# MoE block input: the transpose of gathered token rows moved from TensorE and ScalarE to transposing DMAs on the sync queue, plus an initial fill of the bias rows

A Trainium2 kernel in raw Bass for eight cores, reviewed for correctness before it was run.

## The reference

~~~python
import numpy as np
import jax
import jax.numpy as jnp
def _softmax(x, axis=-1):
    return jax.nn.softmax(x, axis=axis)
def _gelu(x):
    return jax.nn.gelu(x, approximate=True)
def _silu(x):
    return jax.nn.silu(x)
def _sigmoid(x):
    return jax.nn.sigmoid(x)
def _layernorm(x, axis=-1, eps=1e-5):
    m = jnp.mean(x, axis=axis, keepdims=True)
    v = jnp.var(x, axis=axis, keepdims=True)
    return (x - m) / jnp.sqrt(v + eps)
def _scatter_add(tgt, idx, src, axis=0):
    return tgt.at[idx].add(src)
def _segment_sum(src, seg, n):
    return jax.ops.segment_sum(src, seg, n)
kernel_name = 'mk_prb_d1_jaxref_1024_9a9a9c'
def setup_inputs(seed: int = 0):
    np.random.seed(seed)
    _w = jnp.asarray
    def _L0_attn_setup():
        import jax, jax.numpy as jnp
        import numpy as np
        DIM = 1024
        NUM_HEADS = 16
        HEAD_DIM = DIM // NUM_HEADS
        SCALE = HEAD_DIM ** (-0.5)
        WINDOW = 256
        EXT = WINDOW // 2
        B, N = (4, 4096)
        def _local_attention(x, w_qkv, b_qkv, w_proj, b_proj):
            b, n, c = x.shape
            h, hd, w, e = (NUM_HEADS, HEAD_DIM, WINDOW, EXT)
            g = n // w
            kw_len = w + 2 * e
            qkv = (x @ w_qkv.T + b_qkv).reshape(b, n, 3, h, hd).transpose(2, 0, 3, 1, 4)
            q, k, v = (qkv[0], qkv[1], qkv[2])
            qw = q.reshape(b, h, g, w, hd)
            kp = jnp.pad(k, ((0, 0), (0, 0), (e, e), (0, 0)))
            vp = jnp.pad(v, ((0, 0), (0, 0), (e, e), (0, 0)))
            idx = jnp.arange(g)[:, None] * w + jnp.arange(kw_len)[None, :]
            kw = kp[:, :, idx]
            vw = vp[:, :, idx]
            dots = jnp.einsum('bhgqd,bhgkd->bhgqk', qw, kw) * SCALE
            pos = idx - e
            valid = (pos >= 0) & (pos < n)
            dots = jnp.where(valid[None, None, :, None, :], dots, -jnp.inf)
            attn = jax.nn.softmax(dots, axis=-1)
            out = jnp.einsum('bhgqk,bhgkd->bhgqd', attn, vw)
            out = out.reshape(b, h, n, hd).transpose(0, 2, 1, 3).reshape(b, n, c)
            return out @ w_proj.T + b_proj
        key = jax.random.key(seed)
        ks = jax.random.split(key, 5)
        x = jax.random.normal(ks[0], (B, N, DIM), dtype=jnp.float32)
        w_qkv = jax.random.normal(ks[1], (3 * DIM, DIM), dtype=jnp.float32) * 0.02
        b_qkv = jnp.zeros((3 * DIM,), dtype=jnp.float32)
        w_proj = jax.random.normal(ks[2], (DIM, DIM), dtype=jnp.float32) * 0.02
        b_proj = jnp.zeros((DIM,), dtype=jnp.float32)
        return {'x': x, 'w_qkv': w_qkv, 'b_qkv': b_qkv, 'w_proj': w_proj, 'b_proj': b_proj}
    _L0_attn_in = _L0_attn_setup()
    def _L0_ffn_setup():
        import jax, jax.numpy as jnp
        import numpy as np
        E, TOP_K, D, H = (8, 2, 1024, 2048)
        B, S = (2, 2048)
        key = jax.random.key(seed)
        ks = jax.random.split(key, 10)
        s = 0.02
        return {'x': jax.random.normal(ks[0], (B, S, D), dtype=jnp.float32), 'gate_w': jax.random.normal(ks[1], (E, D), dtype=jnp.float32) * s, 'gate_b': jnp.zeros((E,), dtype=jnp.float32), 'w0': jax.random.normal(ks[2], (E, H, D), dtype=jnp.float32) * s, 'b0': jnp.zeros((E, H), dtype=jnp.float32), 'w1': jax.random.normal(ks[3], (E, H, D), dtype=jnp.float32) * s, 'b1': jnp.zeros((E, H), dtype=jnp.float32), 'w2': jax.random.normal(ks[4], (E, D, H), dtype=jnp.float32) * s, 'b2': jnp.zeros((E, D), dtype=jnp.float32)}
    _L0_ffn_in = _L0_ffn_setup()
    _d = {
        "L0_attn_x": _L0_attn_in["x"],
        "L0_attn_w_qkv": _L0_attn_in["w_qkv"],
        "L0_attn_b_qkv": _L0_attn_in["b_qkv"],
        "L0_attn_w_proj": _L0_attn_in["w_proj"],
        "L0_attn_b_proj": _L0_attn_in["b_proj"],
        "L0_ffn_gate_w": _L0_ffn_in["gate_w"],
        "L0_ffn_gate_b": _L0_ffn_in["gate_b"],
        "L0_ffn_w0": _L0_ffn_in["w0"],
        "L0_ffn_b0": _L0_ffn_in["b0"],
        "L0_ffn_w1": _L0_ffn_in["w1"],
        "L0_ffn_b1": _L0_ffn_in["b1"],
        "L0_ffn_w2": _L0_ffn_in["w2"],
        "L0_ffn_b2": _L0_ffn_in["b2"],
    }
    _x0 = _d["L0_attn_x"]
    _d["L0_attn_x"] = jax.random.normal(jax.random.fold_in(jax.random.key(seed), 1), (8, 2048, 1024), dtype=_x0.dtype)
    del _x0
    return _d
def reference(L0_attn_x, L0_attn_w_qkv, L0_attn_b_qkv, L0_attn_w_proj, L0_attn_b_proj, L0_ffn_gate_w, L0_ffn_gate_b, L0_ffn_w0, L0_ffn_b0, L0_ffn_w1, L0_ffn_b1, L0_ffn_w2, L0_ffn_b2):
    def _L0_attn_ref(x, w_qkv, b_qkv, w_proj, b_proj):
        import jax, jax.numpy as jnp
        import numpy as np
        DIM = 1024
        NUM_HEADS = 16
        HEAD_DIM = DIM // NUM_HEADS
        SCALE = HEAD_DIM ** (-0.5)
        WINDOW = 256
        EXT = WINDOW // 2
        B, N = (4, 4096)
        def _local_attention(x, w_qkv, b_qkv, w_proj, b_proj):
            b, n, c = x.shape
            h, hd, w, e = (NUM_HEADS, HEAD_DIM, WINDOW, EXT)
            g = n // w
            kw_len = w + 2 * e
            qkv = (x @ w_qkv.T + b_qkv).reshape(b, n, 3, h, hd).transpose(2, 0, 3, 1, 4)
            q, k, v = (qkv[0], qkv[1], qkv[2])
            qw = q.reshape(b, h, g, w, hd)
            kp = jnp.pad(k, ((0, 0), (0, 0), (e, e), (0, 0)))
            vp = jnp.pad(v, ((0, 0), (0, 0), (e, e), (0, 0)))
            idx = jnp.arange(g)[:, None] * w + jnp.arange(kw_len)[None, :]
            kw = kp[:, :, idx]
            vw = vp[:, :, idx]
            dots = jnp.einsum('bhgqd,bhgkd->bhgqk', qw, kw) * SCALE
            pos = idx - e
            valid = (pos >= 0) & (pos < n)
            dots = jnp.where(valid[None, None, :, None, :], dots, -jnp.inf)
            attn = jax.nn.softmax(dots, axis=-1)
            out = jnp.einsum('bhgqk,bhgkd->bhgqd', attn, vw)
            out = out.reshape(b, h, n, hd).transpose(0, 2, 1, 3).reshape(b, n, c)
            return out @ w_proj.T + b_proj
        return _local_attention(x, w_qkv, b_qkv, w_proj, b_proj)
    def _L0_ffn_ref(x, gate_w, gate_b, w0, b0, w1, b1, w2, b2):
        import jax, jax.numpy as jnp
        import numpy as np
        E, TOP_K, D, H = (8, 2, 1024, 2048)
        B, S = (2, 2048)
        Bn, Sq, Dv = x.shape
        xt = x.reshape(-1, Dv)
        logits = xt @ gate_w.T + gate_b
        top_v, top_i = jax.lax.top_k(logits, TOP_K)
        h0 = jnp.einsum('td,ehd->eth', xt, w0) + b0[:, None, :]
        h1 = jnp.einsum('td,ehd->eth', xt, w1) + b1[:, None, :]
        act = h0 * jax.nn.silu(h1)
        out_all = jnp.einsum('eth,edh->etd', act, w2) + b2[:, None, :]
        out_te = jnp.transpose(out_all, (1, 0, 2))
        sel = jnp.take_along_axis(out_te, top_i[:, :, None], axis=1)
        w = jax.nn.softmax(top_v, axis=-1)[:, :, None]
        out = (w * sel).sum(axis=1)
        return out.reshape(Bn, Sq, Dv)
    x = L0_attn_x
    xn = _layernorm(x, axis=-1)
    x = x + _L0_attn_ref(xn, L0_attn_w_qkv, L0_attn_b_qkv, L0_attn_w_proj, L0_attn_b_proj) + _L0_ffn_ref(xn, L0_ffn_gate_w, L0_ffn_gate_b, L0_ffn_w0, L0_ffn_b0, L0_ffn_w1, L0_ffn_b1, L0_ffn_w2, L0_ffn_b2)
    return x
~~~

## The kernel before

This version passed the check below.

Parts that the change does not touch are left out, as marked.

~~~python
import numpy as np
from contextlib import ExitStack
import concourse.bass as bass
import concourse.mybir as mybir
from concourse.bass_utils import run_bass_kernel_spmd
F32 = mybir.dt.float32
BF16 = mybir.dt.bfloat16
I32 = mybir.dt.int32
U8 = mybir.dt.uint8
AF = mybir.ActivationFunctionType
ALU = mybir.AluOpType
AX = mybir.AxisListType
D = 1024
T = 2048
NH = 16
WIN = 256
NG = T // WIN
NE = 8
HF = 2048
NKT = D // 128
NTT = T // 128
NB = 39
NU = 4
TOUT = T + 128
EXP_SHIFT = -10.0
KB = 1024
A_BYTES = 128 * 8192 * 4
B_BYTES = 128 * 4096 * 4
C_BYTES = 1024 * 4
SKIP = -4
LAG = [1, 2]
LG_AT = [4, 6, 10, 12]
P0 = 0
A_HOME = [67, 83, 99, 115, 11, 27, 147]
B_HOME = [51, 59, 131, 139, 43]
C_HOME = [163, 167, 171, 175]
R_GB = 0
R_DESC = 8
R_THR = 16
R_TOK = 32
R_BLK = 64
R_IOTA = 102
R_EIDX = 142
R_PMOD = 150
R_PIDX = 151
R_I128 = 152
R_FILL = 280
R_HI = 281
R_LO = 282
R_TE = 283
NF = 29
F_A, F_B, F_ROW = 16, 23, 28
SRC = [[(16, 17), (18, 19), (20, 21), (22,)],
       [(23, 24), (25,), (26,), (27,)]]
R_LEN = R_TE + NF * NE
def build_program():
    nc = bass.Bass("TRN2", target_bir_lowering=False)
    x_in = nc.dram_tensor("x", [T, D], F32, kind="ExternalInput")
    wqk_in = nc.dram_tensor("wqk", [4, 128, 4096], F32, kind="ExternalInput")
    wv_in = nc.dram_tensor("wv", [2, 128, 4096], F32, kind="ExternalInput")
    wp_in = nc.dram_tensor("wp", [128, 8192], F32, kind="ExternalInput")
    gt_in = nc.dram_tensor("gt", [128, NKT * 32], F32, kind="ExternalInput")
    xt_in = nc.dram_tensor("xt", [4, 128, NKT * 512], F32, kind="ExternalInput")
    w01_in = nc.dram_tensor("w01", [32 * A_BYTES // 4], F32, kind="ExternalInput")
    w2_in = nc.dram_tensor("w2", [32 * B_BYTES // 4], F32, kind="ExternalInput")
    hb_in = nc.dram_tensor("hb", [32 * C_BYTES // 4], F32, kind="ExternalInput")
    bqk_in = nc.dram_tensor("bqk", [128, 16], F32, kind="ExternalInput")
    bv_in = nc.dram_tensor("bv", [1, D], F32, kind="ExternalInput")
    bproj_in = nc.dram_tensor("bproj", [D], F32, kind="ExternalInput")
    b2_in = nc.dram_tensor("b2", [NE, D], F32, kind="ExternalInput")
    ident_in = nc.dram_tensor("ident", [128, 128], F32, kind="ExternalInput")
    tri_in = nc.dram_tensor("tri", [128, 128], F32, kind="ExternalInput")
    rc_in = nc.dram_tensor("rc", [128, R_LEN], F32, kind="ExternalInput")
    zero_in = nc.dram_tensor("zero", [128, D], F32, kind="ExternalInput")
    out_hbm = nc.dram_tensor("out", [TOUT, D], F32, kind="ExternalOutput")
    xn_hbm = nc.dram_tensor("xn_rows", [TOUT, D], BF16)
    tab_hbm = nc.dram_tensor("blocktab", [NB, NF], I32)
    stack = ExitStack()
    USABLE = 212800
    arena = nc.alloc_sbuf_tensor("arena", [128, USABLE], U8)
# ... lines 81 to 83 left out
    o = 0
    ident = sb("ident_s", [128, 128], BF16, o); o += 256
    tri = sb("tri_s", [128, 128], BF16, o); o += 256
    ones = sb("ones_s", [128, 128], BF16, o); o += 256
# ... lines 88 to 99 left out
    tokw = sb("tokw", [128, 80], I32, o); o += 320
    brow = sb("brow", [128, 1024], F32, o)
    b2w = sb("b2w", [64, D], BF16, o); o += 2048
    gt = sb("gt_s", [128, NKT * 32], F32, o)
    gc = sb("gc_s", [128, NKT * 32], F32, o + 1024)
    gm = sb("gm_s", [128, 32], F32, o + 2048)
    ones32 = sb("ones32", [128, 128], F32, o + 2176)
    fold = sb("fold", [128, 8], F32, o + 2688)
    rt = [sb(f"rt{i}", [128, WIN], F32, (o + 3200 + 31) // 32 * 32 + 1024 * i) for i in range(2)]
    o += 2048
    tab = sb("tab", [1, NB * NF], I32, o); o += NB * NF * 4
    assert o <= 11 * KB, o
    xnT = sb("xnT", [128, NKT, T], BF16, 11 * KB)
    wp = sb("wp_s", [128, 8192], BF16, 11 * KB)
    AOT = [sb(f"AOT{i}", [128, 8 * WIN], BF16, (27 + 4 * i) * KB) for i in range(2)]
    expb = [sb(f"expb{i}", [128, 1024], BF16, (35 + 2 * i) * KB) for i in range(4)]
    cb = [sb(f"cb{k}", [128, 1024], F32, C_HOME[k] * KB) for k in range(NU)]
    wT = sb("wT", [64, T], BF16, 47 * KB)
    wring = [sb(f"wring{i}", [128, 4096], BF16, (43 + 8 * i) * KB) for i in range(3)]
    xT = [sb(f"xT{i}", [128, NKT * 512], F32, (67 + 16 * i) * KB) for i in range(2)]
    qT = sb("qT", [128, NG, 8, WIN], BF16, 99 * KB)
    kT = sb("kT", [128, NTT, 8, 128], BF16, 131 * KB)
    V = sb("V", [128, NTT, D], BF16, 163 * KB)
# ... lines 123 to 197 left out
    assert ro <= 99 * KB, ro
    xgT = [sb(f"xgT{i}", [128, NKT, 128], BF16, (179 + 2 * i) * KB) for i in range(2)]
    t1 = sb("t1", [128, 512], F32, 183 * KB)
    t0 = sb("t0", [128, 512], F32, 185 * KB)
    sil = sb("sil", [128, 512], BF16, 187 * KB)
    act = [sb(f"act{i}", [128, 512], BF16, (188 + i) * KB) for i in range(2)]
    actT = [sb(f"actT{i}", [128, 512], BF16, (190 + i) * KB) for i in range(2)]
    xg = [sb("xg0", [128, D], BF16, 203 * KB), sb("xg1", [128, D], BF16, 205 * KB),
          sb("xg2", [128, D], BF16, 192 * KB)]
    yb = [sb(f"yb{i}", [128, D], F32, (195 + 4 * i) * KB) for i in range(2)]
    pq = [nc.alloc_psum_tensor(f"pq{i}", [128, 1024], F32) for i in range(4)]
    pb = [pq[i // 2][:, (i % 2) * 512:(i % 2) * 512 + 512] for i in range(8)]
    def sem(name):
        return stack.enter_context(nc.semaphore(name))
# ... lines 212 to 215 left out
    d_b2 = sem("d_b2")
    d_xa = [sem(f"d_xa{i}") for i in range(4)]
    d_xst = [sem(f"d_xst{i}") for i in range(4)]
    d_pad = sem("d_pad")
    d_gt = sem("d_gt")
    d_tri = sem("d_tri")
    d_wr = [sem(f"d_wr{i}") for i in range(3)]
    d_xt = [sem(f"d_xt{i}") for i in range(2)]
    d_xp = [sem(f"d_xp{i}") for i in range(2)]
    d_z = [sem(f"d_z{i}") for i in range(2)]
    d_wp = sem("d_wp")
    d_tabs = sem("d_tabs")
    d_tab = sem("d_tab")
    d_A0 = [sem(f"d_Ai{k}") for k in range(NU)]
    d_B0 = [sem(f"d_Bi{k}") for k in range(NU)]
    d_C0 = [sem(f"d_Ci{k}") for k in range(NU)]
    d_Ap = [[[sem(f"d_Ap{k}_{y}_{m}") for m in range(LAG[y] + 1)] for y in range(2)] for k in range(3)]
    d_Bp = [[sem(f"d_Bp{y}_{m}") for m in range(LAG[y] + 1)] for y in range(2)]
    d_Aj = [sem(f"d_Aj{p}") for p in range(2)]
    d_Bj = [[sem(f"d_Bj{k}_{p}") for p in range(2)] for k in range(3)]
    d_row = [sem(f"d_row{p}") for p in range(2)]
    cb_done = sem("cb_done")
    d_xg = [sem(f"d_xg{i}") for i in range(3)]
    d_sc = sem("d_sc")
    set_done = sem("set_done")
    var_done = sem("var_done")
    sd_done = sem("sd_done")
    r_done = sem("r_done")
    xn_done = sem("xn_done")
    xt_mm = sem("xt_mm")
    xt_ev = sem("xt_ev")
    bias_done = sem("bias_done")
    qk_mm = sem("qk_mm")
    qk_ev = sem("qk_ev")
    v_mm = sem("v_mm")
    v_ev = sem("v_ev")
    gsum_mm = sem("gsum_mm")
    gc_done = sem("gc_done")
    lgr_mm = sem("lgr_mm")
    lgr_ev = sem("lgr_ev")
    lgt_mm = sem("lgt_mm")
    msk_done = sem("msk_done")
    pfx_mm = sem("pfx_mm")
    wr_rdy = sem("wr_rdy")
    wt_mm = sem("wt_mm")
    wt_ev = sem("wt_ev")
    ex_done = sem("ex_done")
    oh_rdy = sem("oh_rdy")
    slot_mm = sem("slot_mm")
    tok_rdy = sem("tok_rdy")
    tab_rdy = sem("tab_rdy")
    dots_mm = sem("dots_mm")
    exp_done = sem("exp_done")
    av_mm = sem("av_mm")
    av_ev = sem("av_ev")
    proj_mm = sem("proj_mm")
    z_done = sem("z_done")
    x_mm = sem("x_mm")
    x_ev = sem("x_ev")
    h1_mm = sem("h1_mm")
    h0_mm = sem("h0_mm")
    d1_ev = sem("d1_ev")
    d2_ev = sem("d2_ev")
    d3_ev = sem("d3_ev")
    sil_done = sem("sil_done")
    t_mm = sem("t_mm")
    t_ev = sem("t_ev")
    y_mm = sem("y_mm")
    y_ev = sem("y_ev")
    def klist(g):
        return [kt for kt in range(2 * g - 1, 2 * g + 3) if 0 <= kt < NTT]
    HALVES = [(g, hp, i, klist(g)[2 * i:2 * i + 2])
              for g in range(NG) for hp in range(8) for i in range(2)]
    def RV(reg, hi, lo=0):
        return bass.RuntimeValue.of_register_unchecked(
            reg, min_val=lo, max_val=hi, guaranteed_mod_val=0, out_of_modulus=4)
    def dyn(reg, nbytes):
        at = RV(reg, base + USABLE - nbytes, base)
# ... lines 294 to 300 left out
    def tensor_program(t):
# ... lines 302 to 317 left out
        for n in range(32):
# ... lines 319 to 332 left out
            if n == 27:
# ... lines 334 to 339 left out
                for tt in range(NTT):
                    mm = t.transpose(pb[7].bitcast(BF16)[0:64, tt % 8 * 128:tt % 8 * 128 + 128],
                                     WR(wrow)[:, tt, :], ident[:])
                    if tt == 7:
                        mm.then_inc(wt_mm, 1)
                        t.wait_ge(wt_ev, 1)
                mm.then_inc(wt_mm, 1)
        for u in range(8 * NG + 1):
            for i in range(2):
                n = 2 * u + i
# ... lines 350 to 362 left out
            for i in range(2):
                m = 2 * u - 2 + i
                if m >= 0:
# ... lines 366 to 368 left out
                    t.wait_ge(exp_done, m + 1)
                    if i == 0 and u >= 3:
                        t.wait_ge(av_ev, u - 2)
                    for j, kt in enumerate(kl):
                        first = i == 0 and j == 0
                        last = 2 * i + j == nk - 1
                        for h in range(2):
                            t.matmul(po[h * 64:h * 64 + 64, 0:256],
                                     V[:, kt, hp * 128 + h * 64:hp * 128 + h * 64 + 64],
                                     expb[m % 4][:, h * 512 + j * 256:h * 512 + (j + 1) * 256],
                                     start=first, stop=last, skip_group_check=True)
                        for h in range(2):
                            mm = t.matmul(po[h * 64:h * 64 + 64, 256:512],
                                          ones[:, 0:64],
                                          expb[m % 4][:, h * 512 + j * 256:h * 512 + (j + 1) * 256],
                                          start=False, stop=last, skip_group_check=True)
                    mm.then_inc(av_mm, 1)
            if u >= 9:
                if u == 9:
                    t.wait_ge(d_wp, 16)
                    t.wait_ge(wt_ev, 2)
                    t.wait_ge(bias_done, 1)
                proj_part(t, (u - 1) // 8 - 1, (u - 1) % 8)
        t.wait_ge(av_ev, NG * 8 - 1)
        gather_transpose(t, 0)
        for hp in range(8):
            proj_part(t, NG - 1, hp)
        regs = [t.alloc_register(f"rA{k}") for k in range(NU)]
        regsB = [[t.alloc_register(f"rB{p}{k}") for k in range(NU)] for p in range(2)]
        t.wait_ge(d_tab, 16)
        t.wait_ge(exp_done, len(HALVES))
        for s in range(4 * NB + 2):
            b, c = divmod(s, 4)
            if s < 4 * NB:
                if c == 0:
                    t.reg_load(regs, tab[0:1, b * NF:b * NF + 4])
                    t.reg_load(regsB[b % 2], tab[0:1, b * NF + 4:b * NF + 8])
                    t.wait_ge(x_ev, b + 1)
                if b == 0:
                    t.wait_ge(d_A0[c], 16)
                elif c < 3:
                    wait_early(t, b, d_Ap[c])
                else:
                    t.wait_ge(d_Aj[(b - 1) % 2], 16 * ((b - 1) // 2 + 1))
                if s >= 2:
                    t.wait_ge(d1_ev, s - 1)
                for kt in range(NKT):
                    mm = t.matmul(pb[s % 2], xgT[b % 2][:, kt, :],
                                  dyn(regs[c], 1024).bitcast(BF16),
                                  start=(kt == 0), stop=(kt == NKT - 1))
                    t.reg_add(regs[c], regs[c], 1024)
                mm.then_inc(h1_mm, 1)
                if s >= 2:
                    t.wait_ge(d2_ev, s - 1)
                for kt in range(NKT):
                    mm = t.matmul(pb[2 + s % 2], xgT[b % 2][:, kt, :],
                                  dyn(regs[c], 1024).bitcast(BF16),
                                  start=(kt == 0), stop=(kt == NKT - 1))
                    t.reg_add(regs[c], regs[c], 1024)
                mm.then_inc(h0_mm, 1)
            if 1 <= s <= 4 * NB:
                q = s - 1
                t.wait_ge(d3_ev, q + 1)
                if q >= 1:
                    t.wait_ge(t_ev, q)
                pt = pb[5].bitcast(BF16)[:, (q % 2) * 512:(q % 2) * 512 + 512]
                for j in range(4):
                    mm = t.transpose(pt[:, j * 128:(j + 1) * 128], act[q % 2][:, j * 128:(j + 1) * 128], ident[:])
                mm.then_inc(t_mm, 1)
            if c == 2 and b + 1 < NB:
                gather_transpose(t, b + 1)
            if s >= 2:
                b2, c2 = divmod(s - 2, 4)
                if c2 == 0 and b2 >= 1:
                    t.wait_ge(y_ev, b2)
                if s == 2:
                    t.wait_ge(z_done, 4 * NG)
                t.wait_ge(t_ev, s - 1)
                if b2 == 0:
                    t.wait_ge(d_B0[c2], 16)
                elif c2 == 0:
                    wait_early(t, b2, d_Bp)
                else:
                    t.wait_ge(d_Bj[c2 - 1][(b2 - 1) % 2], 16 * ((b2 - 1) // 2 + 1))
                rb = regsB[b2 % 2][c2]
                for j in range(4):
                    for half in range(2):
                        mm = t.matmul(pb[6 + half], actT[(s - 2) % 2][:, j * 128:(j + 1) * 128],
                                      dyn(rb, 1024).bitcast(BF16),
                                      start=(c2 == 0 and j == 0), stop=(c2 == 3 and j == 3))
                        t.reg_add(rb, rb, 1024)
                mm.then_inc(y_mm, 1)
    def x_transpose(t, tt):
        t.wait_ge(xn_done, tt + 1)
        if tt >= 2:
            t.wait_ge(xt_ev, tt - 1)
        pt = pb[6 + tt % 2].bitcast(BF16)
        for kt in range(NKT):
            mm = t.transpose(pt[:, kt * 128:(kt + 1) * 128], xn[tt % 4][:, kt * 128:(kt + 1) * 128], ident[:])
        mm.then_inc(xt_mm, 1)
    def v_half(t, w, c):
        if w == 0:
            t.wait_ge(d_wr[c], 16)
        if c == 0:
            t.wait_ge(xt_ev, w + 1)
        for kt in range(NKT):
            mm = t.matmul(pb[2 * w + c], xnT[:, kt, w * 128:(w + 1) * 128],
                          wring[c][:, kt * 512:(kt + 1) * 512],
                          start=(kt == 0), stop=(kt == NKT - 1))
        if c == 1:
            mm.then_inc(v_mm, 1)
    def v_tile(t, w):
        t.wait_ge(xt_ev, w + 1)
        t.wait_ge(v_ev, w - 2)
        bk = 2 * (w % 3)
        for kt in range(NKT):
            for c in range(2):
                mm = t.matmul(pb[bk + c], xnT[:, kt, w * 128:(w + 1) * 128],
                              wring[c][:, kt * 512:(kt + 1) * 512],
                              start=(kt == 0), stop=(kt == NKT - 1))
        mm.then_inc(v_mm, 1)
    def qk_tile(t, n):
# ... lines 491 to 497 left out
        else:
            t.wait_ge(qk_ev, n - 2)
        for kt in range(NKT):
            for c in range(2):
                tc = 2 * ps + c
                mm = t.matmul(pb[bk + c], wring[slot][:, kt * 512 + oi * 128:kt * 512 + (oi + 1) * 128],
                              xnT[:, kt, tc * 512:(tc + 1) * 512],
                              start=(kt == 0), stop=(kt == NKT - 1))
        mm.then_inc(qk_mm, 1)
    def raw_logits(t, tb):
# ... lines 508 to 522 left out
            if q >= 0:
                t.wait_ge(landed[y][q % (LAG[y] + 1)], 16 * (q // (LAG[y] + 1) + 1))
    def proj_part(t, g, hp):
        q = hp // 2
        cnt = g * 4 + q
        if hp == 0:
            t.wait_ge(av_ev, 8 * (g + 1))
        if hp % 2 == 0 and cnt >= 2:
            t.wait_ge(z_done, cnt - 1)
        if hp % 2 == 0:
            tt = 2 * g + q // 2
            t.matmul(pb[6 + q % 2], wT[:, tt * 128:(tt + 1) * 128], b2w[:, (q % 2) * 512:(q % 2) * 512 + 512],
                     start=True, stop=False)
        for kk in range(4):
            kt = (hp % 2) * 4 + kk
            mm = t.matmul(pb[6 + q % 2], AOT[g % 2][:, kt * WIN + (q // 2) * 128:kt * WIN + (q // 2) * 128 + 128],
                          wp[:, kt * D + (q % 2) * 512:kt * D + (q % 2) * 512 + 512],
                          start=False, stop=(kt == 7))
        if hp % 2 == 1:
            mm.then_inc(proj_mm, 1)
    def gather_transpose(t, b):
        t.wait_ge(d_xg[b % 3], 16 * (b // 3 + 1))
        if b >= 1:
            t.wait_ge(x_ev, b)
        pt = pb[4].bitcast(BF16)
        for kt in range(NKT):
            mm = t.transpose(pt[:, kt * 128:(kt + 1) * 128], xg[b % 3][:, kt * 128:(kt + 1) * 128], ident[:])
        mm.then_inc(x_mm, 1)
    def vector_program(v):
        v.memset(ceps[:], 1e-5)
        v.memset(cshift[:], EXP_SHIFT)
        v.memset(b2a[:], 0.0).then_inc(set_done, 1)
        v.memset(ones32[:], 1.0)
        v.memset(ones[:], 1.0)
        for tt in range(NTT + 5):
            w = tt - 5
            if w >= 0:
                if w == 0:
                    v.wait_ge(d_bv, 16)
                v.wait_ge(v_mm, w + 1)
                v.tensor_tensor(V[:, w, :], pq[w % 3][:], bvb[:], ALU.add).then_inc(v_ev, 1)
            if 1 <= tt <= NTT:
                p = tt - 1
                v.wait_ge(sd_done, p + 1)
                v.reciprocal(rin[:, 0:1], sdv[:, p:p + 1])
                v.drain()
                v.tensor_tensor(tn1[:, 0:1], rin[:, 0:1], rin[:, 0:1], ALU.mult)
                v.tensor_scalar(out=tn2[:, 0:1], in0=mv[:, p * 2 + 1:p * 2 + 2], scalar1=1e-5, scalar2=-0.5,
# ... lines 571 to 593 left out
        v.tensor_tensor(gc[:].rearrange("p (k e) -> p k e", e=32), gt[:].rearrange("p (k e) -> p k e", e=32),
                        gm[:, None, :].broadcast_to([128, NKT, 32]), ALU.add).then_inc(gc_done, 1)
        bias_rows(v)
        v.drain()
# ... lines 598 to 606 left out
        for i in range(2):
            v.wait_ge(wt_mm, i + 1)
            v.tensor_copy(wT[:, i * 1024:(i + 1) * 1024], pb[7].bitcast(BF16)[0:64, :]).then_inc(wt_ev, 1)
        for g in range(NG):
            for hp in range(8):
                u = g * 8 + hp
                v.wait_ge(av_mm, 2 * (u + 1))
                if hp == 0 and g >= 2:
                    v.wait_ge(proj_mm, 4 * (g - 1))
                v.drain()
                v.reciprocal(rt[u % 2][:], pb[4 + u % 2][:, 256:512])
                v.drain()
                v.tensor_tensor(AOT[g % 2][:, hp * WIN:(hp + 1) * WIN], pb[4 + u % 2][:, 0:256],
                                rt[u % 2][:], ALU.mult).then_inc(av_ev, 1)
                if g >= 1 and hp % 2 == 1:
                    proj_evac(v, g - 1, hp // 2)
        for q in range(4):
            proj_evac(v, NG - 1, q)
        v.memset(brow[:], 0.0).then_inc(cb_done, 1)
        for s in range(4 * NB):
            b, c = divmod(s, 4)
            if b == 0:
# ... lines 629 to 631 left out
            v.tensor_tensor(t1[:], pb[s % 2], cb[c][:, 0:512], ALU.add).then_inc(d1_ev, 1)
            v.wait_ge(h0_mm, s + 1)
            v.tensor_tensor(t0[:], pb[2 + s % 2], cb[c][:, 512:1024], ALU.add).then_inc(d2_ev, 1)
            v.wait_ge(sil_done, s + 1)
# ... lines 636 to 638 left out
            v.tensor_tensor(act[s % 2][:], t0[:], sil[:], ALU.mult).then_inc(d3_ev, 1)
            if b + 1 < NB:
                if c == 0:
                    v.wait_ge(d_row[b % 2], 64 * (b // 2 + 1))
                mm = v.stream_shuffle(cb[c][:], brow[:], [c] * 32)
                if c == 3:
                    mm.then_inc(cb_done, 1)
    def bias_rows(v):
        v.wait_ge(d_b2, 16 * 5)
# ... lines 648 to 852 left out
    def scalar_program(s):
        s.dma_start(out=bqk[:], in_=bqk_in[:]).then_inc(d_bq, 16)
        s.wait_ge(set_done, 1)
        s.activation(out=warm[:], in_=ceps[:], func=AF.Sqrt, bias=ceps[:], scale=1.0)
        for tt in range(NTT + 2):
            if 1 <= tt <= NTT:
                p = tt - 1
                s.wait_ge(r_done, p + 1)
                if p >= 4:
                    s.wait_ge(xt_mm, p - 3)
                    s.wait_ge(d_xst[p % 4], 16 * (p // 4))
                s.activation(out=xn[p % 4][:], in_=xa[p % 4][:], func=AF.Identity,
                             bias=nmr[:, p:p + 1], scale=rstd[:, p:p + 1]).then_inc(xn_done, 1)
            q = tt - 2
            if q >= 0:
                s.wait_ge(xt_mm, q + 1)
                s.activation(out=xnT[:, :, q * 128:(q + 1) * 128],
                             in_=pb[6 + q % 2].bitcast(BF16).rearrange("p (k x) -> p k x", x=128),
                             func=AF.Copy).then_inc(xt_ev, 1)
            if tt < NTT:
                s.wait_ge(var_done, tt + 1)
                s.activation(out=sdv[:, tt:tt + 1], in_=mv[:, tt * 2 + 1:tt * 2 + 2], func=AF.Sqrt,
                             bias=ceps[:], scale=1.0).then_inc(sd_done, 1)
            if tt == 2:
# ... lines 877 to 887 left out
        for n in range(32):
# ... lines 889 to 891 left out
            if ot < 8:
                s.activation(out=qT[:, 4 * ps:4 * ps + 4, ot, :], in_=src[:].rearrange("p (g x) -> p g x", x=WIN),
                             func=AF.Identity, bias=bqk[:, ot:ot + 1], scale=1.0).then_inc(qk_ev, 1)
            else:
                s.activation(out=kT[:, 8 * ps:8 * ps + 8, ot - 8, :], in_=src[:].rearrange("p (g x) -> p g x", x=128),
                             func=AF.Identity, bias=bqk[:, ot:ot + 1], scale=1.0).then_inc(qk_ev, 1)
            if n == 16:
                s.wait_ge(msk_done, 1)
                s.activation(out=ex21[:], in_=d21[:], func=AF.Exp).then_inc(ex_done, 1)
        for n, (g, hp, i, kl) in enumerate(HALVES):
            s.wait_ge(dots_mm, n + 1)
            if n >= 4:
                s.wait_ge(av_mm, n - 3)
            if len(kl) == 2:
                s.activation(out=expb[n % 4][:], in_=pq[n % 2][:], func=AF.Exp,
                             bias=cshift[:], scale=0.125).then_inc(exp_done, 1)
            else:
                s.activation(out=expb[n % 4][:].rearrange("p (h x) -> p h x", x=512)[:, :, 0:256],
                             in_=pq[n % 2][:].rearrange("p (h x) -> p h x", x=512)[:, :, 0:256], func=AF.Exp,
                             bias=cshift[:], scale=0.125).then_inc(exp_done, 1)
        s.wait_ge(x_mm, 1)
        s.activation(out=xgT[0][:], in_=pb[4].bitcast(BF16).rearrange("p (k x) -> p k x", x=128),
                     func=AF.Copy).then_inc(x_ev, 1)
        for st in range(4 * NB + 2):
            b, c = divmod(st, 4)
            if st < 4 * NB:
                s.wait_ge(d1_ev, st + 1)
                if st >= 1:
                    s.wait_ge(d3_ev, st)
                s.activation(out=sil[:], in_=t1[:], func=AF.Silu).then_inc(sil_done, 1)
            if c == 2 and b + 1 < NB:
                s.wait_ge(x_mm, b + 2)
                s.activation(out=xgT[(b + 1) % 2][:], in_=pb[4].bitcast(BF16).rearrange("p (k x) -> p k x", x=128),
                             func=AF.Copy).then_inc(x_ev, 1)
            if 1 <= st <= 4 * NB:
                q = st - 1
                s.wait_ge(t_mm, q + 1)
                if q >= 2:
                    s.wait_ge(y_mm, q - 1)
                s.activation(out=actT[q % 2][:], in_=pb[5].bitcast(BF16)[:, (q % 2) * 512:(q % 2) * 512 + 512],
                             func=AF.Copy).then_inc(t_ev, 1)
            if c == 1 and b >= 1:
                yb_ = b - 1
                s.wait_ge(y_mm, 4 * (yb_ + 1))
                if yb_ == 0:
                    s.wait_ge(tok_rdy, 1)
                    s.wait_ge(d_z[0], 16 * 8)
                    s.wait_ge(d_z[1], 16 * 8)
                if yb_ >= 2:
                    s.wait_ge(d_sc, 16 * (yb_ - 1))
                s.activation(out=yb[yb_ % 2][:], in_=pq[3][:], func=AF.Identity,
                             scale=tokw[:, 2 * yb_ + 1:2 * yb_ + 2].bitcast(F32)).then_inc(y_ev, 1)
    def sync_program(q):
        for tt in range(4):
# ... lines 946 to 953 left out
                q.dma_start(out=xa[tt % 4][:], in_=x_in[(tt + 4) * 128:(tt + 5) * 128, :]).then_inc(d_xa[tt % 4], 16)
            q.dma_start(out=xn_hbm[tt * 128:(tt + 1) * 128, :], in_=xn[tt % 4][:]).then_inc(d_xst[tt % 4], 16)
        for tb in range(2):
            q.dma_start(out=xT[tb][:], in_=xt_in[tb]).then_inc(d_xt[tb], 16)
        q.dma_start(out=xn_hbm[T:TOUT, :], in_=zero_in[:, 0:512].bitcast(BF16)).then_inc(d_pad, 16)
        q.dma_start(out=out_hbm[T:TOUT, :], in_=zero_in[:]).then_inc(d_pad, 16)
        for tb in range(2, 4):
            q.wait_ge(lgr_mm, tb - 1)
            q.dma_start(out=xT[tb % 2][:], in_=xt_in[tb]).then_inc(d_xt[tb % 2], 16)
        q.wait_ge(slot_mm, 1)
        for tt in range(2):
            q.dma_start(out=xp[tt][:], in_=x_in[tt * 128:(tt + 1) * 128, :]).then_inc(d_xp[tt], 16)
        q.wait_ge(tab_rdy, 1)
        q.dma_start(out=tab_hbm[:], in_=tabi[0:NB, :]).then_inc(d_tabs, 16)
        q.wait_ge(d_tabs, 16)
        for tt in range(NTT):
            if tt == NTT - 2:
                q.wait_ge(av_mm, len(HALVES))
                q.wait_ge(av_ev, 8 * NG)
                q.dma_start(out=tab[:], in_=tab_hbm[:].rearrange("b f -> (b f)")[None, :]).then_inc(d_tab, 16)
                for k in range(NU):
                    load_C(q, k)
            q.wait_ge(z_done, 2 * (tt + 1))
            q.dma_start(out=out_hbm[tt * 128:(tt + 1) * 128, :], in_=xp[tt % 2][:]).then_inc(d_z[tt % 2], 16)
            if tt + 2 < NTT:
                q.wait_ge(d_z[tt % 2], 16 * (tt // 2 + 1))
                q.dma_start(out=xp[tt % 2][:], in_=x_in[(tt + 2) * 128:(tt + 3) * 128, :]).then_inc(d_xp[tt % 2], 16)
        rs = q.alloc_register("qrow")
        q.wait_ge(d_tab, 16)
        for b in range(NB - 1):
            q.reg_load([rs], tab[0:1, b * NF + F_ROW:b * NF + F_ROW + 1])
            q.wait_ge(cb_done, b + 1)
            for i in range(4):
                q.dma_start(out=brow[32 * i:32 * i + 4, :],
                            in_=hb_in[:].bitcast(U8)[bass.ds(RV(rs, 28 * C_BYTES), NU * C_BYTES)].bitcast(F32).rearrange("(k f) -> k f", k=NU),
                            bounds_check="skip_entire_dma").then_inc(d_row[b % 2], 16)
    def load_C(q, k):
        q.dma_start(out=cb[k][:],
                    in_=hb_in[k * C_BYTES // 4:(k + 1) * C_BYTES // 4][None, :].partition_broadcast(128)
                    ).then_inc(d_C0[k], 16)
    def gpsimd_program(g):
        g.dma_start(out=ident[:], in_=ident_in[:]).then_inc(d_id, 16)
        for c in range(2):
            g.dma_start(out=wring[c][:], in_=wv_in[c], max_dma_last_dim=8192).then_inc(d_wr[c], 16)
        g.wait_ge(v_mm, 4)
        g.dma_start(out=wring[2][:], in_=wqk_in[0], max_dma_last_dim=8192).then_inc(d_wr[2], 16)
        g.dma_start(out=tri[:], in_=tri_in[:]).then_inc(d_tri, 16)
        g.wait_ge(v_mm, NTT)
        for ld in range(1, 3):
            g.dma_start(out=wring[ld - 1][:], in_=wqk_in[ld], max_dma_last_dim=8192).then_inc(d_wr[ld - 1], 16)
        g.wait_ge(qk_mm, 8)
        g.dma_start(out=wring[2][:], in_=wqk_in[3], max_dma_last_dim=8192).then_inc(d_wr[2], 16)
        g.wait_ge(qk_mm, 32)
        g.dma_start(out=wp[:], in_=wp_in[:], max_dma_last_dim=8192).then_inc(d_wp, 16)
        def load_A(k):
            g.dma_start(out=arena[:, A_HOME[k] * KB:A_HOME[k] * KB + 16384].bitcast(BF16),
                        in_=w01_in[k * A_BYTES // 4:(k + 1) * A_BYTES // 4].rearrange("(p f) -> p f", p=128),
# ... lines 1011 to 1023 left out
        def gather(b):
            g.indirect_dma_start(out=xg[b % 3][:], out_offset=None, in_=xn_hbm[:],
                                 in_offset=bass.IndirectOffsetOnAxis(ap=tokw[:, 2 * b:2 * b + 1], axis=0)
                                 ).then_inc(d_xg[b % 3], 16)
        gather(0)
        gather(1)
# ... lines 1030 to 1039 left out
        g.wait_ge(av_mm, len(HALVES))
        ra = [g.alloc_register(f"ga{k}") for k in range(NU)]
        rb = [g.alloc_register(f"gb{k}") for k in range(NU)]
        r3 = g.alloc_register("gb3p")
        sa = [g.alloc_register(f"gsa{k}") for k in range(7)]
# ... lines 1045 to 1047 left out
        def stream_A(home, src, done):
            g.dma_start(out=dyn(home, 16384).bitcast(BF16),
                        in_=w01_in[:].bitcast(U8)[bass.ds(RV(src, 31 * A_BYTES), A_BYTES)].bitcast(F32).rearrange("(p f) -> p f", p=128),
                        max_dma_last_dim=8192, bounds_check="skip_entire_dma").then_inc(done, 16)
        def stream_B(home, src, done):
            g.dma_start(out=dyn(home, 8192).bitcast(BF16),
                        in_=w2_in[:].bitcast(U8)[bass.ds(RV(src, 31 * B_BYTES), B_BYTES)].bitcast(F32).rearrange("(p f) -> p f", p=128),
                        max_dma_last_dim=8192, bounds_check="skip_entire_dma").then_inc(done, 16)
        def scatter(b):
            g.wait_ge(y_ev, b + 1)
            if b == 0:
                g.wait_ge(d_z[0], 16 * 8)
                g.wait_ge(d_z[1], 16 * 8)
            if b >= 1:
                g.wait_ge(d_sc, 16 * b)
            g.indirect_dma_start(out=out_hbm[:], out_offset=bass.IndirectOffsetOnAxis(ap=tokw[:, 2 * b:2 * b + 1], axis=0),
                                 in_=yb[b % 2][:], in_offset=None, compute_op=ALU.add).then_inc(d_sc, 16)
        for b in range(NB):
            if b + 2 < NB:
                if b >= 1:
                    g.wait_ge(x_mm, b)
                gather(b + 2)
            if b < NB - 1:
                g.reg_load(ra, tab[0:1, b * NF + 8:b * NF + 12])
                g.reg_load(sa, tab[0:1, b * NF + F_A:b * NF + F_A + 7])
                if b >= 1:
                    g.wait_ge(h0_mm, 4 * b)
                else:
                    g.wait_ge(z_done, 4 * NG)
                for k in range(3):
                    for y in range(2):
                        stream_A(ra[k], sa[2 * k + y], d_Ap[k][y][b % (LAG[y] + 1)])
            if b >= 1:
                g.reg_load([r3], tab[0:1, (b - 1) * NF + 15:(b - 1) * NF + 16])
                g.reg_load([s3], tab[0:1, (b - 1) * NF + F_B + 4:(b - 1) * NF + F_B + 5])
                g.wait_ge(y_mm, 4 * (b - 1) + 3)
                stream_B(r3, s3, d_Bj[2][(b - 1) % 2])
            if b < NB - 1:
                g.reg_load(rb, tab[0:1, b * NF + 12:b * NF + 16])
                g.reg_load(sb_, tab[0:1, b * NF + F_B:b * NF + F_B + 5])
                g.wait_ge(h0_mm, 4 * b + 1)
                stream_A(ra[3], sa[6], d_Aj[b % 2])
                if b >= 1:
# ... lines 1091 to 1093 left out
            if b >= 1:
                scatter(b - 1)
            if b < NB - 1:
                for k in range(1, 3):
                    g.wait_ge(y_mm, 4 * b + k)
                    stream_B(rb[k], sb_[1 + k], d_Bj[k - 1][b % 2])
        scatter(NB - 1)
        for y in range(2):
            for m in range(LAG[y] + 1):
                n = len(range(m, NB - 1, LAG[y] + 1))
                for k in range(3):
                    g.wait_ge(d_Ap[k][y][m], 16 * n)
                g.wait_ge(d_Bp[y][m], 16 * n)
        g.wait_ge(d_sc, 16 * NB)
    with nc.Block() as block:
        @block.tensor
# ... lines 1110 to 1125 left out
def route_constants(base):
# ... lines 1127 to 1145 left out
    for e in range(NE):
        te[F_ROW, e] = min(4 * (e + 1), 28) * C_BYTES
        for r in range(2):
            for k in range(NU):
                nxt = min(4 * (e + 1), 28) + k
                te[4 * r + k, e] = base + homes[r][(4 * e + k) % len(homes[r])] * KB
# ... lines 1152 to 1156 left out
def kernel(L0_attn_x, L0_attn_w_qkv, L0_attn_b_qkv, L0_attn_w_proj, L0_attn_b_proj,
# ... lines 1158 to 1163 left out
    def cols(w, n):
        g = w.shape[0] // n
        return c_(w.reshape(g, n, NKT, 128).transpose(0, 3, 2, 1).reshape(g, 128, NKT * n))
    w0 = f(L0_ffn_w0).reshape(NE * NU, 512, D)
    w1 = f(L0_ffn_w1).reshape(NE * NU, 512, D)
    w01 = np.empty((32, 128, 2, NKT, 512), np.float32)
    w01[:, :, 0] = w1.reshape(32, 512, NKT, 128).transpose(0, 3, 2, 1)
    w01[:, :, 1] = w0.reshape(32, 512, NKT, 128).transpose(0, 3, 2, 1)
    w2 = c_(f(L0_ffn_w2).reshape(NE, D, NU, 4, 128).transpose(0, 2, 4, 3, 1))
    hb = np.stack([f(L0_ffn_b1).reshape(32, 512), f(L0_ffn_b0).reshape(32, 512)], axis=1)
    nc, base = build_program()
    rc = route_constants(base)
    rc[:, R_GB:R_GB + 8] = f(L0_ffn_gate_b)[None, :]
    gt = np.zeros((128, NKT, 32), np.float32)
    gt[:, :, :NE] = f(L0_ffn_gate_w).reshape(NE, NKT, 128).transpose(2, 1, 0)
    shared = {
        "wqk": cols(wqkv[:2 * D], 512),
        "wv": cols(wqkv[2 * D:], 512),
        "wp": cols(f(L0_attn_w_proj), D)[0],
        "gt": gt.reshape(128, NKT * 32),
        "w01": w01.reshape(-1),
        "w2": w2.reshape(-1),
# ... lines 1186 to 1189 left out
        "b2": f(L0_ffn_b2),
        "ident": np.eye(128, dtype=np.float32),
        "tri": np.triu(np.ones((128, 128), np.float32), 1),
        "rc": rc,
# ... lines 1194 to 1196 left out
    for c in range(8):
        m = dict(shared)
        m["x"] = c_(x[c])
        m["xt"] = c_(x[c].reshape(4, 512, NKT, 128).transpose(0, 3, 2, 1)).reshape(4, 128, NKT * 512)
        in_maps.append(m)
    res = run_bass_kernel_spmd(nc, in_maps, core_ids=list(range(8)))
# ... lines 1203 to 1205 left out
~~~

## The change

The change takes the per-block transpose of gathered rows `xg` into `xgT` off TensorE and ScalarE. One crossbar DMA transpose per block, issued from the sync queue, replaces eight PE transposes into `pb[4]` and a ScalarE copy. `x_ev` now counts DMA completions, 16 per block, and it gates both TensorE's use of `xgT` and GpSimd's reuse of the `xg` buffers. The change also fills `brow` with the first expert's bias rows, so that a skipped dynamic row load leaves valid data there.

~~~diff
--- before.py
+++ after.py
@@ -232,8 +232,9 @@
     d_Ap = [[[sem(f"d_Ap{k}_{y}_{m}") for m in range(LAG[y] + 1)] for y in range(2)] for k in range(3)]
     d_Bp = [[sem(f"d_Bp{y}_{m}") for m in range(LAG[y] + 1)] for y in range(2)]
     d_Aj = [sem(f"d_Aj{p}") for p in range(2)]
     d_Bj = [[sem(f"d_Bj{k}_{p}") for p in range(2)] for k in range(3)]
+    d_rowi = sem("d_rowi")
     d_row = [sem(f"d_row{p}") for p in range(2)]
     cb_done = sem("cb_done")
     d_xg = [sem(f"d_xg{i}") for i in range(3)]
     d_sc = sem("d_sc")
@@ -269,9 +270,8 @@
     av_mm = sem("av_mm")
     av_ev = sem("av_ev")
     proj_mm = sem("proj_mm")
     z_done = sem("z_done")
-    x_mm = sem("x_mm")
     x_ev = sem("x_ev")
     h1_mm = sem("h1_mm")
     h0_mm = sem("h0_mm")
     d1_ev = sem("d1_ev")
@@ -388,10 +388,8 @@
                     t.wait_ge(d_wp, 16)
                     t.wait_ge(wt_ev, 2)
                     t.wait_ge(bias_done, 1)
                 proj_part(t, (u - 1) // 8 - 1, (u - 1) % 8)
-        t.wait_ge(av_ev, NG * 8 - 1)
-        gather_transpose(t, 0)
         for hp in range(8):
             proj_part(t, NG - 1, hp)
         regs = [t.alloc_register(f"rA{k}") for k in range(NU)]
         regsB = [[t.alloc_register(f"rB{p}{k}") for k in range(NU)] for p in range(2)]
@@ -402,9 +400,9 @@
             if s < 4 * NB:
                 if c == 0:
                     t.reg_load(regs, tab[0:1, b * NF:b * NF + 4])
                     t.reg_load(regsB[b % 2], tab[0:1, b * NF + 4:b * NF + 8])
-                    t.wait_ge(x_ev, b + 1)
+                    t.wait_ge(x_ev, 16 * (b + 1))
                 if b == 0:
                     t.wait_ge(d_A0[c], 16)
                 elif c < 3:
                     wait_early(t, b, d_Ap[c])
@@ -434,10 +432,8 @@
                 pt = pb[5].bitcast(BF16)[:, (q % 2) * 512:(q % 2) * 512 + 512]
                 for j in range(4):
                     mm = t.transpose(pt[:, j * 128:(j + 1) * 128], act[q % 2][:, j * 128:(j + 1) * 128], ident[:])
                 mm.then_inc(t_mm, 1)
-            if c == 2 and b + 1 < NB:
-                gather_transpose(t, b + 1)
             if s >= 2:
                 b2, c2 = divmod(s - 2, 4)
                 if c2 == 0 and b2 >= 1:
                     t.wait_ge(y_ev, b2)
@@ -539,16 +535,8 @@
                           wp[:, kt * D + (q % 2) * 512:kt * D + (q % 2) * 512 + 512],
                           start=False, stop=(kt == 7))
         if hp % 2 == 1:
             mm.then_inc(proj_mm, 1)
-    def gather_transpose(t, b):
-        t.wait_ge(d_xg[b % 3], 16 * (b // 3 + 1))
-        if b >= 1:
-            t.wait_ge(x_ev, b)
-        pt = pb[4].bitcast(BF16)
-        for kt in range(NKT):
-            mm = t.transpose(pt[:, kt * 128:(kt + 1) * 128], xg[b % 3][:, kt * 128:(kt + 1) * 128], ident[:])
-        mm.then_inc(x_mm, 1)
     def vector_program(v):
         v.memset(ceps[:], 1e-5)
         v.memset(cshift[:], EXP_SHIFT)
         v.memset(b2a[:], 0.0).then_inc(set_done, 1)
@@ -908,22 +896,15 @@
             else:
                 s.activation(out=expb[n % 4][:].rearrange("p (h x) -> p h x", x=512)[:, :, 0:256],
                              in_=pq[n % 2][:].rearrange("p (h x) -> p h x", x=512)[:, :, 0:256], func=AF.Exp,
                              bias=cshift[:], scale=0.125).then_inc(exp_done, 1)
-        s.wait_ge(x_mm, 1)
-        s.activation(out=xgT[0][:], in_=pb[4].bitcast(BF16).rearrange("p (k x) -> p k x", x=128),
-                     func=AF.Copy).then_inc(x_ev, 1)
         for st in range(4 * NB + 2):
             b, c = divmod(st, 4)
             if st < 4 * NB:
                 s.wait_ge(d1_ev, st + 1)
                 if st >= 1:
                     s.wait_ge(d3_ev, st)
                 s.activation(out=sil[:], in_=t1[:], func=AF.Silu).then_inc(sil_done, 1)
-            if c == 2 and b + 1 < NB:
-                s.wait_ge(x_mm, b + 2)
-                s.activation(out=xgT[(b + 1) % 2][:], in_=pb[4].bitcast(BF16).rearrange("p (k x) -> p k x", x=128),
-                             func=AF.Copy).then_inc(x_ev, 1)
             if 1 <= st <= 4 * NB:
                 q = st - 1
                 s.wait_ge(t_mm, q + 1)
                 if q >= 2:
@@ -970,8 +951,9 @@
             if tt == NTT - 2:
                 q.wait_ge(av_mm, len(HALVES))
                 q.wait_ge(av_ev, 8 * NG)
                 q.dma_start(out=tab[:], in_=tab_hbm[:].rearrange("b f -> (b f)")[None, :]).then_inc(d_tab, 16)
+                gathered_transpose(q, 0)
                 for k in range(NU):
                     load_C(q, k)
             q.wait_ge(z_done, 2 * (tt + 1))
             q.dma_start(out=out_hbm[tt * 128:(tt + 1) * 128, :], in_=xp[tt % 2][:]).then_inc(d_z[tt % 2], 16)
@@ -979,15 +961,27 @@
                 q.wait_ge(d_z[tt % 2], 16 * (tt // 2 + 1))
                 q.dma_start(out=xp[tt % 2][:], in_=x_in[(tt + 2) * 128:(tt + 3) * 128, :]).then_inc(d_xp[tt % 2], 16)
         rs = q.alloc_register("qrow")
         q.wait_ge(d_tab, 16)
+        q.wait_ge(cb_done, 1)
+        for i in range(4):
+            q.dma_start(out=brow[32 * i:32 * i + 4, :],
+                        in_=hb_in[0:NU * C_BYTES // 4].rearrange("(k f) -> k f", k=NU)).then_inc(d_rowi, 16)
+        q.wait_ge(d_rowi, 64)
         for b in range(NB - 1):
             q.reg_load([rs], tab[0:1, b * NF + F_ROW:b * NF + F_ROW + 1])
-            q.wait_ge(cb_done, b + 1)
+            if b > 0:
+                q.wait_ge(cb_done, b + 1)
             for i in range(4):
                 q.dma_start(out=brow[32 * i:32 * i + 4, :],
                             in_=hb_in[:].bitcast(U8)[bass.ds(RV(rs, 28 * C_BYTES), NU * C_BYTES)].bitcast(F32).rearrange("(k f) -> k f", k=NU),
                             bounds_check="skip_entire_dma").then_inc(d_row[b % 2], 16)
+            if b >= 1:
+                q.wait_ge(h0_mm, 4 * b)
+            gathered_transpose(q, b + 1)
+    def gathered_transpose(q, b):
+        q.wait_ge(d_xg[b % 3], 16 * (b // 3 + 1))
+        q.dma_start_transpose(out=xgT[b % 2][:], in_=xg[b % 3][:]).then_inc(x_ev, 16)
     def load_C(q, k):
         q.dma_start(out=cb[k][:],
                     in_=hb_in[k * C_BYTES // 4:(k + 1) * C_BYTES // 4][None, :].partition_broadcast(128)
                     ).then_inc(d_C0[k], 16)
@@ -1064,9 +1058,9 @@
                                  in_=yb[b % 2][:], in_offset=None, compute_op=ALU.add).then_inc(d_sc, 16)
         for b in range(NB):
             if b + 2 < NB:
                 if b >= 1:
-                    g.wait_ge(x_mm, b)
+                    g.wait_ge(x_ev, 16 * b)
                 gather(b + 2)
             if b < NB - 1:
                 g.reg_load(ra, tab[0:1, b * NF + 8:b * NF + 12])
                 g.reg_load(sa, tab[0:1, b * NF + F_A:b * NF + F_A + 7])
~~~

## The check

The check is the build for the chip, then a run in the instruction-level simulator with its race detector on. The run must end, and the outputs must be finite and agree with the reference within bounds. The ways it can end:

A. it passes
B. a data race: two accesses to the same memory (SBUF, PSUM or DRAM) that nothing orders, a PSUM bank conflict among them
C. a semaphore race: a wait that different increments can meet, or an increment or clear that is not ordered with a wait and can change what the wait sees
D. deadlock or hang: instructions wait on each other for ever, whether the build finds the cycle, the simulator stops, or the run times out
E. NaN or inf turns up in an output or on the way
F. wrong values: finite, but they differ from the reference by more than the check allows
G. a read of memory that was never written or still holds another tile's data, or an access out of bounds
H. the build refuses the kernel: no space, an operand or instruction that the hardware rules do not allow, or a check of the builder such as low-precision accumulation
I. the chip stops the program with an error

## The review, before the run

Call the transpose for block b T_b. There are 39 of them, all issued from the sync queue, and each adds 16 to the single semaphore `x_ev`.

**`x_ev`, the place to trust least.** TensorE waits `t.wait_ge(x_ev, 16 * (b + 1))` before block b. GpSimd waits `g.wait_ge(x_ev, 16 * b)` before it refills an `xg` buffer. Both waits are sound only if T_{b+1} cannot add to `x_ev` while T_b is still in flight.
- T_0 is issued at `tt == NTT - 2`. The queue then waits on `z_done`, `d_tab`, `cb_done` and `d_rowi`, and issues T_1 after `d_xg[1]`. None of these follows from T_0 landing, because the projections and the memset of `brow` do not read `xgT`. So 32 increments can be pending while TensorE waits for 16.
- For b >= 1, T_{b+1} follows `q.wait_ge(h0_mm, 4 * b)`. That proves block b-1 finished, hence `x_ev >= 16 * b`, which covers T_0 to T_{b-1} only. T_b was issued one iteration earlier and nothing has waited for it.
- `cb_done >= b + 1` also proves only block b-1. `d_xg[(b+1) % 3]` proves a gather that GpSimd issued after `x_ev >= 16 * (b - 1)`.

So T_b and T_{b+1} can be in flight together on one semaphore, and the wait for 16(b+1) can be met by a mixture of their increments. Issue order on the sync queue does not help. The Trainium skill's page "DMA: Bandwidth & Descriptors" says that completion is not FIFO per issuing engine, and that two in-flight DMAs sharing a semaphore can satisfy a wait before the earlier one has landed.

The rest of the kernel avoids this pattern. `d_xg` has three semaphores, `d_xt`, `d_xp` and `d_z` have two each, `d_Ap` has LAG+1, and `d_sc` is waited out before each scatter. The old `x_ev` was incremented by ScalarE in order, so one counter sufficed. Parity semaphores would repair it, since T_{b+2} already follows TensorE's wait for T_b. Waiting for T_b before issuing T_{b+1} would also do.

**`xgT` reuse.** T_{b+1} overwrites the buffer of block b-1. `h0_mm >= 4b` covers all of that block's h1 and h0 matmuls, so this is safe. `xgT` overlays `V` at 179–183 KB, and the sync queue waits `av_mm` for all halves before T_0.

**`xg` reuse.** gather(b+2) overwrites the buffer read by T_{b-1}. The target of 16b is the right count, but it has the same ambiguity with T_b.

**PSUM.** `pb[4]` is no longer used in the MoE phase. `pb[5]` still follows the last attention read through `av_ev` 64 in `proj_part(NG-1, 0)`, so the removed `av_ev` wait is subsumed.

**Bias rows.** The fill follows `cb_done >= 1`, which is the memset. `d_rowi >= 64` counts all four DMAs and comes before the dynamic loads. The vector reads still wait for `d_row`. This is safe.

**Deadlock.** T_b needs only blocks up to b-2 and gather(b). gather(b) needs `x_ev >= 16(b-2)` and earlier GpSimd work, so no cycle appears. gather(0) is issued before GpSimd's `av_mm` wait.

**Operands.** The source is SBUF bf16 [128, 1024] and the destination is SBUF bf16 [128, 8, 128]. The dtype is 2 bytes, the partition count is a multiple of 16, and the KB offsets suit the 32-byte alignment if the arena base does. The issuer is HWDGE. The wanted layout is `xgT[p, k, x] = xg[x, 128k + p]`. How the builder maps a 2-D input to a 3-D output is not visible, so some risk of refusal or wrong order remains. All transposes come from one stream, so the cross-stream corruption rule does not apply.

**Numerics.** Both paths move bf16 without arithmetic, so values should not change.

Chances: A 20, B 8, C 55, D 2, E 1, F 4, G 1, H 8, I 1.

Forecast: C.

## The result

The version failed with a semaphore race.

~~~text
SemaphoreRace: SP (I-17194) increments semaphore 209:x_ev from 16 to 32 and is not ordered after PE (I-3385)'s wait for it >= 16, which can be met by SP (I-17172) (incremented it to 16) and also by this update: on hardware the wait may pass after either.
~~~

## The repair

A later version passed the same check. Against the failing version:

~~~diff
--- before.py
+++ after.py
@@ -265,19 +265,19 @@
     slot_mm = sem("slot_mm")
     tok_rdy = sem("tok_rdy")
     tab_rdy = sem("tab_rdy")
     dots_mm = sem("dots_mm")
     exp_done = sem("exp_done")
     av_mm = sem("av_mm")
     av_ev = sem("av_ev")
     proj_mm = sem("proj_mm")
     z_done = sem("z_done")
-    x_ev = sem("x_ev")
+    x_ev = [sem(f"x_ev{i}") for i in range(2)]
     h1_mm = sem("h1_mm")
     h0_mm = sem("h0_mm")
     d1_ev = sem("d1_ev")
     d2_ev = sem("d2_ev")
     d3_ev = sem("d3_ev")
     sil_done = sem("sil_done")
     t_mm = sem("t_mm")
     t_ev = sem("t_ev")
     y_mm = sem("y_mm")
@@ -395,19 +395,19 @@
         regsB = [[t.alloc_register(f"rB{p}{k}") for k in range(NU)] for p in range(2)]
         t.wait_ge(d_tab, 16)
         t.wait_ge(exp_done, len(HALVES))
         for s in range(4 * NB + 2):
             b, c = divmod(s, 4)
             if s < 4 * NB:
                 if c == 0:
                     t.reg_load(regs, tab[0:1, b * NF:b * NF + 4])
                     t.reg_load(regsB[b % 2], tab[0:1, b * NF + 4:b * NF + 8])
-                    t.wait_ge(x_ev, 16 * (b + 1))
+                    t.wait_ge(x_ev[b % 2], 16 * (b // 2 + 1))
                 if b == 0:
                     t.wait_ge(d_A0[c], 16)
                 elif c < 3:
                     wait_early(t, b, d_Ap[c])
                 else:
                     t.wait_ge(d_Aj[(b - 1) % 2], 16 * ((b - 1) // 2 + 1))
                 if s >= 2:
                     t.wait_ge(d1_ev, s - 1)
                 for kt in range(NKT):
@@ -974,19 +974,19 @@
             for i in range(4):
                 q.dma_start(out=brow[32 * i:32 * i + 4, :],
                             in_=hb_in[:].bitcast(U8)[bass.ds(RV(rs, 28 * C_BYTES), NU * C_BYTES)].bitcast(F32).rearrange("(k f) -> k f", k=NU),
                             bounds_check="skip_entire_dma").then_inc(d_row[b % 2], 16)
             if b >= 1:
                 q.wait_ge(h0_mm, 4 * b)
             gathered_transpose(q, b + 1)
     def gathered_transpose(q, b):
         q.wait_ge(d_xg[b % 3], 16 * (b // 3 + 1))
-        q.dma_start_transpose(out=xgT[b % 2][:], in_=xg[b % 3][:]).then_inc(x_ev, 16)
+        q.dma_start_transpose(out=xgT[b % 2][:], in_=xg[b % 3][:]).then_inc(x_ev[b % 2], 16)
     def load_C(q, k):
         q.dma_start(out=cb[k][:],
                     in_=hb_in[k * C_BYTES // 4:(k + 1) * C_BYTES // 4][None, :].partition_broadcast(128)
                     ).then_inc(d_C0[k], 16)
     def gpsimd_program(g):
         g.dma_start(out=ident[:], in_=ident_in[:]).then_inc(d_id, 16)
         for c in range(2):
             g.dma_start(out=wring[c][:], in_=wv_in[c], max_dma_last_dim=8192).then_inc(d_wr[c], 16)
         g.wait_ge(v_mm, 4)
@@ -1053,19 +1053,19 @@
                 g.wait_ge(d_z[0], 16 * 8)
                 g.wait_ge(d_z[1], 16 * 8)
             if b >= 1:
                 g.wait_ge(d_sc, 16 * b)
             g.indirect_dma_start(out=out_hbm[:], out_offset=bass.IndirectOffsetOnAxis(ap=tokw[:, 2 * b:2 * b + 1], axis=0),
                                  in_=yb[b % 2][:], in_offset=None, compute_op=ALU.add).then_inc(d_sc, 16)
         for b in range(NB):
             if b + 2 < NB:
                 if b >= 1:
-                    g.wait_ge(x_ev, 16 * b)
+                    g.wait_ge(h0_mm, 4 * (b - 1) + 1)
                 gather(b + 2)
             if b < NB - 1:
                 g.reg_load(ra, tab[0:1, b * NF + 8:b * NF + 12])
                 g.reg_load(sa, tab[0:1, b * NF + F_A:b * NF + F_A + 7])
                 if b >= 1:
                     g.wait_ge(h0_mm, 4 * b)
                 else:
                     g.wait_ge(z_done, 4 * NG)
                 for k in range(3):
~~~

## Which parts matter

Each of these was run through the same check:

- only the part of the repair at lines 1062 to 1062 (from `g.wait_ge(x_ev, 16 * b)`) of the failing version: failed with a semaphore race, as before

## Why

**The fault.** Every transposing DMA increments the same counter: `q.dma_start_transpose(out=xgT[b % 2][:], in_=xg[b % 3][:]).then_inc(x_ev, 16)`. Call the one for block b T_b. TensorE waits `t.wait_ge(x_ev, 16 * (b + 1))` and reads the count as "T_0 to T_b have all landed". That holds only if T_{b+1} cannot increment until T_b has landed or the wait has passed.

The old counter was raised by ScalarE activations, one at a time in program order. The new increments come from DMAs, which finish independently once issued.

**How the message arises.** TensorE's only wait for `x_ev` >= 16 is the one at b == 0. The first SP increment, 0 to 16, is T_0, issued at `tt == NTT - 2`. The next, 16 to 32, is T_1, issued in the first trip of `for b in range(NB - 1)`.

Between them SP waits on `z_done`, `d_tab`, `cb_done`, `d_rowi` and `d_xg[1]`; the `d_z` wait stands under `if tt + 2 < NTT:` and no longer runs. The `h0_mm` wait is skipped, because it stands under `if b >= 1:`. None of these waits depends on T_0 landing or on TensorE passing its wait. So TensorE's wait can be met with the help of T_1, which is the tool's statement.

**Later blocks.** T_{b+1} waits `q.wait_ge(h0_mm, 4 * b)`, which shows only that the h1 and h0 matmuls of block b-1 are done. T_b was issued one trip earlier and nothing has waited for it. GpSimd's `g.wait_ge(x_ev, 16 * b)` is ambiguous in the same way, between T_{b-1} and T_b.

**What the repair does.** `x_ev` becomes two semaphores by parity, incremented as `x_ev[b % 2]` and waited for by TensorE as `16 * (b // 2 + 1)`. The next increment on block b's semaphore is T_{b+2}. It is issued after `h0_mm >= 4 * (b + 1)`, so after TensorE finished the h1 and h0 matmuls of block b and passed its wait for T_b. One wait then has one possible source. This is a cure, because the count again proves that T_b landed.

The GpSimd line becomes `g.wait_ge(h0_mm, 4 * (b - 1) + 1)`. TensorE reaches that count only after its wait for T_{b-1}, so `xg[(b - 1) % 3]` has been read before gather(b+2) overwrites it. GpSimd already waited for this same value in its previous trip, with `g.wait_ge(h0_mm, 4 * b + 1)`, so the line adds no delay.

**What the partial run decides.** With only the GpSimd line changed, the check still failed with a semaphore race. That line alone is therefore not enough; the count that TensorE waits for has to be mended as well.

Some edit of the GpSimd line is forced, because `x_ev` is now a list. Whether it had to be `h0_mm` is not settled. Waiting for `x_ev[(b - 1) % 2] >= 16 * ((b - 1) // 2 + 1)` looks sound, since T_{b+1} is issued only after T_{b-1} has landed; not run. Making SP wait for T_b before it issues T_{b+1} should also work; not run.

**Unrelated lines.** The `brow` fill with `d_rowi`, the removed PE transposes and ScalarE copies, and the 2-D to 3-D operands of the transpose stay unchanged in the version that passed.

## On a chip

It can do harm in principle: the Trainium skill's page "DMA: Bandwidth & Descriptors" says that DMAs of one issuing engine need not complete in order, and that two in flight on one semaphore have let a wait pass over stale data. Here TensorE could multiply a partly written `xgT`. By the code T_{b+1} follows T_b by roughly a block of matmuls for b >= 1, and T_1 follows T_0 behind the last projections and the fill of `brow`, so a visible error is probably rare; no chip run is shown.

## The review in hindsight

The review forecast C and was right. The deciding step was to list every wait between T_0 and T_1 and ask of each whether it follows from T_0 landing: "None of these follows from T_0 landing". It then drew the arithmetic the tool later reported: "So 32 increments can be pending while TensorE waits for 16." Its proposed parity semaphores are the core of the later repair, with the right reason, that T_{b+2} already follows TensorE's wait for T_b.

One step is loose. From `h0_mm >= 4 * b` it concludes "hence `x_ev >= 16 * b`, which covers T_0 to T_{b-1} only". With the shared counter, 16b does not prove even that, because T_b's increments may stand in for some of T_{b-1}'s. The same gap lies under its "this is safe" on `xgT` reuse, where T_{b+1} overwrites the buffer that T_{b-1} fills. It does not affect the forecast.

## What to carry to other kernels

When work moves from a compute engine to a DMA, re-examine the counter that announced it. Increments attached to the compute instructions of one in-order engine arrive in the order of the work, but DMAs in flight together mix theirs: a wait that counts off one DMA before the later ones needs the next to be issued after that DMA landed or after the wait on it has passed. For each pair of consecutive increments, find the wait that proves this, and check the first trip separately, where a guard such as `if b >= 1:` may skip it. If up to n can be in flight, consider n semaphores in rotation, and check that the DMA which reuses a semaphore is issued after the wait for the earlier DMA on it has passed.
